# A change to a kernel

A Trainium2 kernel in raw Bass. Each change is traced through the code before it is run; then its result is given, and at the end why.

## The inputs

From the reference program:

~~~python
kernel_name = 'mk_hybrid_d1_jaxref_r4_f2c84c'
~~~

The reference program's inputs, by name, type and shape:

~~~text
L0_attn_a_X: float32 [4, 2048, 256]
L0_attn_a_q_proj: float32 [256, 256]
L0_attn_a_k_proj: float32 [256, 256]
L0_attn_a_v_proj: float32 [256, 256]
L0_attn_a_o_proj: float32 [256, 256]
L0_attn_b_W_k: float32 [256, 256]
L0_attn_b_W_v: float32 [256, 256]
L0_attn_b_W_c: float32 [256, 256]
L0_attn_b_leaky_key_beta: float32 [1, 16, 1, 1]
L0_attn_b_key_scale: float32 [1, 16, 1, 1]
L0_attn_b_v_coef: float32 [1, 16, 1, 1]
L0_attn_b_val_scale: float32 [1, 16, 1, 1]
L0_ffn_W_r: float32 [256, 256]
L0_ffn_W_k: float32 [256, 256]
L0_ffn_W_v: float32 [256, 256]
L0_ffn_mu_r: float32 [256]
L0_ffn_mu_k: float32 [256]
~~~

## The kernel

This version passes the check below. Parts that the changes do not touch are left out, as marked.

~~~python
from contextlib import ExitStack
import concourse.bass as bass
from concourse import mybir
F32 = mybir.dt.float32
BF16 = mybir.dt.bfloat16
I32 = mybir.dt.int32
ACT = mybir.ActivationFunctionType
ALU = mybir.AluOpType
AX_X = mybir.AxisListType.X
P = 128
B, S, D, H = 4, 2048, 256, 16
DK = D // H
KT = D // P
NT = S // P
CH = 512
NCH = S // CH
TB = CH // P
HG = 4
NHG = H // HG
HS = 32
EPS = 1e-5
# ... lines 22 to 34 left out
RSQRT_MAGIC = 0x5F3759DF
WQ, WK, WV, WO, FR, FK, FV, BK, BV, BC = range(10)
# ... lines 37 to 50 left out
GB = 3
# ... lines 52 to 54 left out
NP_BUF = 4
# ... lines 56 to 58 left out
    for i, bk in enumerate(BANKS):
# ... lines 60 to 69 left out
LAST_GROUP = [max(i // GB for st, _, _ in VALUE_SETS for i, u in st if u[0] == qc) for qc in range(NCH)]
TURN_GROUP = [min(g + 3, NG - 1) for g in LAST_GROUP]
LOADS = len(PART_RUNS) + 2
# ... lines 73 to 84 stand in the diff
    with ExitStack() as ctx:
        def sb(name, shape, dt=F32):
            return ctx.enter_context(nc.sbuf_tensor(name, shape, dt))
        def sem(name):
            return ctx.enter_context(nc.semaphore(name))
        part_d = {"A": nc.dram_tensor("part_a", (2, 3 * DK, H, S), BF16, kind="Internal").ap(),
                  "B": nc.dram_tensor("part_b", (1, 3 * DK, H, S), BF16, kind="Internal").ap()}
        rows_d = nc.dram_tensor("max_rows", (2, 3, HG * S), BF16, kind="Internal").ap()
        wT = sb("wT", [P, 10, KT, D])
        x_res = sb("x_res", [P, NT, D])
        xnT = sb("xnT", [P, KT, S + 4])
# ... lines 96 to 101 left out
        ident = sb("ident", [P, P])
# ... lines 103 to 105 left out
        head_sel = sb("head_sel", [P, KT, H], BF16)
# ... lines 107 to 111 left out
        decay = sb("decay", [P, KT])
        v_coef = sb("v_coef", [P, KT])
        mu = sb("mu", [P, 2, KT])
        ln_st = sb("ln_st", [P, TB, 6])
        ln_mv = sb("ln_mv", [P, TB, 2])
        nw_v = sb("nw_v", [P, P])
        nw_y = sb("nw_y", [P, P])
        nw_u = sb("nw_u", [P, P])
# ... lines 120 to 144 left out
        kT = high[:, 0:KT * S].rearrange("p (k n) -> p k n", k=KT)
        vT = high[:, KT * S:2 * KT * S].rearrange("p (k n) -> p k n", k=KT)
        w_nat = high[:, 0:10 * 512].rearrange("p (w m d) -> p w m d", w=10, m=KT)
        xnt_a = [o_tok[:, TB * i:TB * (i + 1), :] for i in range(2)]
        sq_k, sq_v = (o_tok[:, TB * i:TB * (i + 1), :].rearrange("p t d -> p (t d)") for i in range(2))
# ... lines 150 to 160 stand in the diff
        def tok_bank(bk0, tb):
            return ps[:, bk0 + tb // 2, (tb % 2) * D:(tb % 2 + 1) * D]
# ... lines 163 to 173 left out
        s_x = [sem(f"x_loaded{c}") for c in range(NCH)]
        s_dve = sem("vector_step")
        s_ln = {k: sem(f"ln_{k}_ready") for k in ("a", "ffn", "b")}
        s_lnT = {k: sem(f"ln_{k}_transposed") for k in ("a", "ffn", "b")}
        s_lnC = {k: sem(f"ln_{k}_channel_major") for k in ("a", "ffn", "b")}
# ... lines 179 to 185 stand in the diff
        s_nrm = sem("norms_in_psum")
        s_nmax = sem("norm_max")
        s_flc = sem("flag_column")
        s_flr = sem("flag_row")
        s_fl = sem("flags_ready")
# ... lines 191 to 193 left out
        s_res = sem("attention_residual")
# ... lines 195 to 203 left out
        s_x2 = sem("ffn_residual")
        s_kb = sem("b_keys_in_psum")
        s_kraw = sem("b_keys_copied")
        s_vb = sem("b_values_in_psum")
        s_vraw = sem("b_values_copied")
        s_scan = sem("b_keys_decayed")
        s_vd = sem("b_value_difference")
        s_vm = sem("b_values_mixed")
        s_kt = sem("b_keys_token_major")
        s_vt = sem("b_values_token_major")
        s_sqk = sem("b_key_squares")
        s_sqv = sem("b_value_squares")
        s_kn = sem("b_keys_normed")
        s_vall = sem("b_values_normed")
# ... lines 218 to 225 stand in the diff
        for a in "AB":
            att[a] = {n: sem(f"{n}_{a}") for n in (
                "kq0", "kq1", "scores", "probs", "p_free", "vst",
                "o_ev", "o_T", "o_free", "o_step", "mx_scores", "mx_used", "mx_col", "mx_T", "mx_step", "mx_row",
                "mx_dma")}
        def held(eng):
            eng.sem_inc(s_held, 1)
# ... lines 233 to 236 left out
        def _(sp):
# ... lines 238 to 253 left out
            def load_parts(a, u, hg, cols):
                for side, r, part, n in PART_RUNS:
                    src = part_d[a][(1 - side) if a == "A" else 0, part * DK:(part + n) * DK,
                                    bass.ds(hg * HG, HG), cols]
                    dst = stage[r * DK:(r + n) * DK, 2 * u + side, :].rearrange("e (j n) -> e j n", j=HG)[:, :, cols]
                    sp.dma_start(dst, src).then_inc(att[a][f"kq{u}"], 16)
# ... lines 260 to 283 left out
            def attend(a, b):
                with sp.Fori(0, NHG // 2) as g:
                    inst = b * NHG + g * 2
                    maxima_rows(a, 0, g * 2, inst)
                    load_group(a, 1, g * 2 + 1, inst + 1)
                    maxima_rows(a, 1, g * 2 + 1, inst + 1)
                    with sp.If(g < NHG // 2 - 1):
                        load_group(a, 0, at_most(g * 2 + 2, NHG - 1), inst + 2)
            def store_part(a, side, m, i, c, done):
                for r in range(3):
                    sp.dma_start(part_d[a][side, r * DK:(r + 1) * DK, m * (H // KT):(m + 1) * (H // KT),
                                           c * CH:(c + 1) * CH].rearrange("e h n -> h e n"),
                                 parts[i][:, r, :]).then_inc(done, 16)
            def load_x(b, c):
                sp.dma_start(x_res[:, TB * c:TB * (c + 1), :],
                             x_d[bass.ds(b, 1), c].rearrange("o p t d -> (o p) t d")).then_inc(s_x[c], 16)
            x_d = t["X"].rearrange("b (c t p) d -> b c p t d", p=P, t=TB)
            out_d = out.rearrange("b (c t p) d -> b c p t d", p=P, t=TB)
            for c in range(NCH):
                load_x(0, c)
# ... lines 304 to 315 stand in the diff
                sp.wait_ge(s_vraw, (b + 1) * NCH)
                sp.wait_ge(s_x2, b * 2 * NCH + NCH)
                held(sp)
# ... lines 319 to 329 stand in the diff
                for c in range(NCH):
                    sp.wait_ge(s_x2, b * 2 * NCH + NCH + c + 1)
                    sp.dma_start(out_d[bass.ds(b, 1), c].rearrange("o p t d -> (o p) t d"),
                                 x_res[:, TB * c:TB * (c + 1), :]).then_inc(s_out[c], 16)
# ... lines 334 to 336 left out
            for c in range(NCH):
                sp.wait_ge(s_out[c], B * 16)
        @block.gpsimd
        def _(pool):
            steps = [0]
            def step(ins):
                steps[0] += 1
                ins.then_inc(s_pool, 1)
            def settle():
                pool.wait_ge(s_pool, steps[0])
# ... lines 347 to 368 left out
            step(pool.affine_select(out=head_sel[:, :, :], in_=head_sel[:, :, :], compare_op=ALU.is_ge, fill=0.0,
                                    base=0, pattern=[[P, KT], [-DK, H]], channel_multiplier=1))
# ... lines 371 to 373 left out
            step(pool.affine_select(out=head_sel[:, :, :], in_=head_sel[:, :, :], compare_op=ALU.is_ge, fill=0.0,
                                    base=DK - 1, pattern=[[-P, KT], [DK, H]], channel_multiplier=-1))
            step(pool.affine_select(out=sel_ch[:, :], in_=sel_ch[:, :], compare_op=ALU.is_ge, fill=0.0,
                                    base=DK - 1, pattern=[[-1, D]], channel_multiplier=DK))
# ... lines 378 to 388 stand in the diff
                sm = att[a]
                for u in range(2):
                    inst = b * NHG + g * 2 + u
                    pool.wait_ge(sm["p_free"], (inst + 1) * NG)
                    held(pool)
                    pool.tensor_copy(
                        v_st[:, u, :, :, 0:DK],
                        v_all[:, :, bass.ds((g * 2 + u) * HG * DK, HG * DK)]
                        .rearrange("p t (j e) -> p t j e", j=HG)).then_inc(sm["vst"], 1)
            def mix(b, p):
                for c in range(NCH):
                    f = b * 2 * NCH + p * NCH + c
                    pool.wait_ge(s_lnC["ffn"], f + 1)
                    now, before = xnT[:, :, c * CH + 1:c * CH + 1 + CH], xnT[:, :, c * CH:c * CH + CH]
                    if c >= 1:
                        pool.wait_ge(s_xr, f)
                    pool.tensor_tensor(x_diff, now, before, ALU.subtract).then_inc(s_diff, 1)
                    pool.wait_ge(s_relu, f + 1)
                    pool.tensor_tensor(k_act, k_act, k_act, ALU.mult).then_inc(s_kact, 1)
# ... lines 408 to 417 stand in the diff
                    attend("A", b, g)
                mix(b, 0)
                for c in range(NCH):
                    e = b * NCH + c
                    pool.wait_ge(s_vraw, b * NCH + min(c + 2, NCH))
                    held(pool)
                    if c >= 1:
                        pool.wait_ge(s_vm, e)
# ... lines 426 to 441 left out
        def _(act):
            for i in range(10):
                act.wait_ge(s_wt_ps, i + 1)
                nc.scalar.copy(wT[:, i].rearrange("p k n -> p (k n)"), ps[:, i % 8, :]).then_inc(s_wt, 1)
# ... lines 446 to 449 left out
            nc.scalar.activation(head_row[:, 0:2, :], head_row[:, 0:2, :], ACT.Exp,
                                 scale=EXP_SCALING).then_inc(s_hp, 1)
# ... lines 452 to 464 stand in the diff
                        nc.scalar.activation(
# ... lines 466 to 471 stand in the diff
                def o_copy(c):
                    channel_major(oT, 0, s_oTp, f0 + c + 1, s_oTc)
                def b_inputs(c):
                    cols = slice(c * CH, (c + 1) * CH)
# ... lines 476 to 479 left out
                for c in range(NCH):
# ... lines 481 to 485 left out
                    nc.scalar.activation(k_act, ps[:, 0:2, :], ACT.Relu).then_inc(s_relu, 1)
                    act.wait_ge(s_rp, f + 1)
                    if c >= 1:
                        act.wait_ge(s_x2, f)
                    nc.scalar.activation(r_gate.rearrange("p t d -> p (t d)"), bank2(6),
                                         ACT.Sigmoid).then_inc(s_sig, 1)
# ... lines 492 to 500 stand in the diff
                        act.wait_ge(s_nrm, e)
                    for i in range(4):
                        act.wait_ge(s_qk, e * 4 + i + 1)
                        if c >= 1:
# ... lines 505 to 536 stand in the diff
            for a in "AB":
                pe.sem_inc(att[a]["p_free"], P_FREE_0)
            pe.wait_ge(s_const, 1)
            pe.wait_ge(s_w, 160)
            for i in range(10):
                if i >= 8:
                    pe.wait_ge(s_wt, i - 7)
                for kt in range(KT):
                    for m in range(KT):
                        last = pe.transpose(ps[:, i % 8, kt * D + m * P:kt * D + (m + 1) * P],
# ... lines 547 to 556 left out
            def to_channels(bk, src):
                for kt in range(KT):
                    for tb in range(TB):
                        last = pe.transpose(ps[:, bk + kt, tb * P:(tb + 1) * P], src[:, tb, kt * P:(kt + 1) * P],
                                            ident[:, :])
                return last
            def to_tokens(bk, src):
                for tb in range(TB):
                    for kt in range(KT):
                        last = pe.transpose(tok_bank(bk, tb)[:, kt * P:(kt + 1) * P],
                                            src[:, kt, tb * P:(tb + 1) * P], ident[:, :])
                return last
            def project_channels(bk, w, m, src):
                for kt in range(KT):
                    last = pe.matmul(ps[:, bk, :], wT[:, w, kt, m * P:(m + 1) * P], src[:, kt, :],
                                     start=(kt == 0), stop=(kt == KT - 1))
                return last
            def project_tokens(bk, w, src):
                for tb in range(TB):
                    for kt in range(KT):
                        last = pe.matmul(tok_bank(bk, tb), src[:, kt, tb * P:(tb + 1) * P], wT[:, w, kt, :],
                                         start=(kt == 0), stop=(kt == KT - 1))
                return last
            def row_maxima(a, u, j, n):
# ... lines 581 to 590 stand in the diff
                                         start=True, stop=True)
                        if diag:
                            last = pe.matmul(o[:, w - P:w], ident_b[:, :], mask_qk[a][:, :], start=False, stop=True,
                                             skip_group_check=True)
                    last.then_inc(sm["mx_scores"], 1)
                pe.wait_ge(sm["mx_col"], n + 1)
                pe.transpose(ps[0:NT, 6, 0:P], row_max[:, :], ident[:, :]).then_inc(sm["mx_T"], 1)
                pe.wait_ge(sm["mx_dma"], (n + 1) * 48)
            def attend(a, b):
# ... lines 600 to 658 left out
                with pe.Fori(0, NHG // 2) as g:
                    for u in range(2):
# ... lines 661 to 676 left out
                        for gi in range(NG):
                            ahead(gi)
                            products(u, inst, gi)
# ... lines 680 to 685 stand in the diff
                def o_turn(c):
                    pe.wait_ge(att["AB"[p]]["o_free"], ((b + 1) * NHG - 1) * NCH + c + 3)
                    if c >= 2:
                        pe.wait_ge(s_x2, f0 + c - 1)
                    to_channels(0, o_tok[:, TB * c:TB * (c + 1), :]).then_inc(s_oTp, 1)
                def o_project(c):
                    pe.wait_ge(s_oTc, f0 + c + 1)
                    if c >= 1:
                        pe.wait_ge(s_res, f0 + c)
                    project_tokens(2, WO if p == 0 else BC, oT).then_inc(s_oproj, 1)
# ... lines 696 to 732 left out
                for c in range(NCH):
# ... lines 734 to 740 left out
                        b_turn(c - 1)
                    ffn_out(c)
# ... lines 743 to 757 stand in the diff
                    xc = xnT[:, :, c * CH + 1:c * CH + 1 + CH]
                    pe.wait_ge(s_lnC["a"], e + 1)
# ... lines 760 to 766 stand in the diff
                        pe.wait_ge(s_vcopy, e)
                    project_tokens(6, WV, xc).then_inc(s_v, 1)
                    pe.wait_ge(s_h, e * 4 + 4)
                    if c + 1 < NCH:
                        pe.wait_ge(s_lnC["a"], e + 2)
                    else:
# ... lines 773 to 779 stand in the diff
                held(pe)
                pe.matmul(ps[0:1, 0, 0:H], fl_col[:, :], ident[0:H, 0:H], start=True, stop=True).then_inc(s_flr, 1)
                pe.wait_ge(s_fl, b + 1)
# ... lines 783 to 813 stand in the diff
        def _(dve):
            for a in "AB":
                dve.sem_inc(att[a]["o_free"], 2)
# ... lines 817 to 820 left out
            nc.vector.tensor_tensor(head_row[:, 2, :], head_row[:, 0, :], head_row[:, 0, :],
                                    ALU.mult).then_inc(s_hp, 1)
            dve.wait_ge(s_hp, 5)
            nc.vector.tensor_scalar(flags["B"][:, 0:H], head_row[:, 2, :], SAFE, None, ALU.is_gt)
# ... lines 825 to 827 left out
            nc.vector.tensor_scalar(flags["B"][:, H:H + NHG], fl_any[:, :], SAFE, None, ALU.is_gt)
            dve.wait_ge(s_hp_ps, 1)
            for kt in range(KT):
                nc.vector.tensor_copy(decay[:, kt:kt + 1], ps[:, 0, 2 * kt:2 * kt + 1])
                nc.vector.tensor_copy(v_coef[:, kt:kt + 1], ps[:, 0, 2 * kt + 1:2 * kt + 2])
# ... lines 833 to 881 stand in the diff
                    sm = att[a]
# ... lines 883 to 889 stand in the diff
                    nc.vector.tensor_tensor(row_max[:, :], pmax[:, 0, :], pmax[:, 1, :],
                                            ALU.max).then_inc(sm["mx_col"], 1)
                    dve.wait_ge(sm["mx_T"], n + 1)
                    mt = ps[0:NT, 6, 0:P]
                    nc.vector.tensor_scalar(m_part[0][:, :], mt, -1.0, None, ALU.mult).then_inc(sm["mx_step"], 1)
                    dve.wait_ge(sm["mx_step"], n * 3 + 1)
                    nc.vector.scalar_tensor_tensor(m_rest[:, :], mt, -1.0, m_part[0][:, :], ALU.mult,
                                                   ALU.subtract).then_inc(sm["mx_step"], 1)
# ... lines 898 to 902 left out
                def attend(a):
# ... lines 904 to 913 left out
                                    dve.sem_inc(sm["mx_used"], NMP)
# ... lines 915 to 918 left out
                            dve.sem_inc(sm["mx_used"], NMP * HG)
# ... lines 920 to 940 left out
                    with dve.Fori(0, NHG // 2) as g:
                        for u in range(2):
# ... lines 943 to 947 left out
                            else:
# ... lines 949 to 954 stand in the diff
                        return x_res[:, TB * c:TB * (c + 1), :].rearrange("p t d -> p (t d)")
                    def attention_residual(c):
                        dve.wait_ge(s_oproj, f0 + c + 1)
                        nc.vector.tensor_tensor(chunk(c), chunk(c), bank2(2), ALU.add).then_inc(s_res, 1)
                        dve.wait_ge(s_res, f0 + c + 1)
                        layernorm(c, "ffn", f0 + c, xnt[0], min(c, 1))
                    def token_shift(c):
                        f = f0 + c
                        dve.wait_ge(s_diff, f + 1)
                        before = xnT[:, :, c * CH:c * CH + CH]
# ... lines 965 to 974 left out
                    def ffn_residual(c):
# ... lines 976 to 979 left out
                        step(nc.vector.tensor_tensor(gate, gate, bank2(0), ALU.mult))
                        settle()
                        nc.vector.tensor_tensor(chunk(c), chunk(c), gate, ALU.add).then_inc(s_x2, 1)
                        dve.wait_ge(s_x2, f + 1)
# ... lines 984 to 1010 stand in the diff
                step(nc.vector.tensor_reduce(n_top[:, :], n_max[:, :, :], AX_X, ALU.max))
                settle()
                step(nc.vector.tensor_tensor(fl_prod[:, :], n_top[:, 0:1], n_top[:, 1:2], ALU.mult))
                settle()
                nc.vector.tensor_scalar(fl_col[:, :], fl_prod[:, :], 1.1 * SCALE["A"] ** 2, SAFE * SAFE, ALU.mult,
                                        ALU.is_gt).then_inc(s_flc, 1)
                dve.wait_ge(s_flr, b + 1)
                nc.vector.tensor_copy(flags["A"][:, 0:H], ps[0:1, 0, 0:H])
                step(nc.vector.tensor_reduce(fl_any[:, :], ps[0:1, 0, 0:H].rearrange("o (g j) -> o g j", j=HG), AX_X,
                                             ALU.max))
                settle()
                held(dve)
                nc.vector.tensor_copy(flags["A"][:, H:H + NHG], fl_any[:, :]).then_inc(s_fl, 1)
                dve.wait_ge(s_fl, b + 1)
# ... lines 1025 to 1055 stand in the diff
                    for side, (ready, sq) in enumerate(((s_sqk, sq_k), (s_sqv, sq_v))):
                        dve.wait_ge(ready, e + 1)
                        step(nc.vector.tensor_reduce(nw_v[:, side * nh:(side + 1) * nh],
                                                     sq.rearrange("p (g e) -> p g e", e=DK), AX_X, ALU.add))
# ... lines 1060 to 1073 left out
                    settle()
                    if c >= 1:
                        dve.wait_ge(s_knT, 2 * e)
# ... lines 1077 to 1093 stand in the diff
                    if c + 2 < NCH:
                        scan(c + 2)
# ... lines 1096 to 1126 left out
~~~

## The check

Each version is built for the chip and then run in the instruction-level simulator with its race detector on. The run must end, and the outputs must be finite and agree with the reference within bounds. A version can fail by a data race, a semaphore race, a deadlock, NaN or inf, wrong values, a read of memory that it has not written, or a refusal by the build. The simulator fills memory that was never written with NaN and refuses most reads of bytes that still belong to an earlier tile.

## Change 1, to the kernel above

~~~diff
--- before.py
+++ after.py
@@ -73,12 +73,14 @@
 LOADS_0 = NCH * len(PART_RUNS) + 2
 KQ0 = 16 * (LOADS_0 + (NHG // 2 - 1) * LOADS)
 assert NG % 2 == 0 and 2 * NG % NP_BUF == 0
+MAX_GB = 2
+MAX_BUF = 2 * GB // MAX_GB
 MAX_PIECES = []
 for _qb in range(NT):
     _n = _qb // TB + 1
-    MAX_PIECES.append((_qb, 0, min(_n, GB)))
-    if _n > GB:
-        MAX_PIECES.append((_qb, GB, _n - GB))
+    MAX_PIECES.append((_qb, 0, min(_n, MAX_GB)))
+    if _n > MAX_GB:
+        MAX_PIECES.append((_qb, MAX_GB, _n - MAX_GB))
 NMP = len(MAX_PIECES)
 DVE_STEPS = 1024
 def hybrid_kernel(nc, t, out):
@@ -150,11 +152,11 @@
         kn_tok = o_tok[:, 2 * TB:3 * TB, :]
         v_mix = o_tok[:, 3 * TB:4 * TB, :].rearrange("p t d -> p (t d)").rearrange("p (k n) -> p k n", k=KT)
         pf = probs[:, :, :].rearrange("p a n -> p (a n)")
-        parts = [pf[:, i * 768:(i + 1) * 768].bitcast(BF16).rearrange("p (r n) -> p r n", r=3) for i in range(4)]
+        parts = [pf[:, at:at + 768].bitcast(BF16).rearrange("p (r n) -> p r n", r=3) for at in (0, 768, 4608, 5376)]
+        oT = pf[:, 1536:2560].rearrange("p (k n) -> p k n", k=KT)
+        v_diff = oT
         rest = [pf[:, 3072 + i * CH:3072 + (i + 1) * CH] for i in range(2)]
-        oT = pf[:, 4096:5120].rearrange("p (k n) -> p k n", k=KT)
-        v_diff = oT
-        sq_b = [pf[:, 5120 + i * 256:5376 + i * 256].bitcast(BF16) for i in range(4)]
+        sq_b = [pf[:, at:at + 256].bitcast(BF16) for at in (2560, 2816, 4096, 4352)]
         ps = ctx.enter_context(nc.psum_tensor("ps", [P, 8, CH], F32))
         def bank2(i):
             return ps[:, i:i + 2, :].rearrange("p a n -> p (a n)")
@@ -179,7 +181,8 @@
         s_qk = sem("qk_in_psum")
         s_h = sem("qk_high_part")
         s_r1 = sem("qk_rest")
-        s_ml = sem("qk_low_parts")
+        s_mid = sem("qk_mid_part")
+        s_low = sem("qk_low_part")
         s_parts = [sem(f"qk_stored{i}") for i in range(4)]
         s_v = sem("v_in_psum")
         s_vcopy = sem("v_copied")
@@ -218,8 +221,9 @@
         s_knT = sem("b_keys_channel_major")
         s_hB = sem("b_key_high_part")
         s_r1B = sem("b_key_rest")
-        s_mlB = sem("b_key_low_parts")
-        s_partsB = [sem(f"b_key_stored{i}") for i in range(2)]
+        s_midB = sem("b_key_mid_part")
+        s_lowB = sem("b_key_low_part")
+        s_partsB = [sem(f"b_key_stored{i}") for i in range(4)]
         s_out = [sem(f"out_stored{c}") for c in range(NCH)]
         s_held = sem("wait_passed")
         att = {}
@@ -304,12 +308,17 @@
             with sp.Fori(0, B) as b:
                 load_rows("A", 0)
                 for c in range(NCH):
-                    for i in range(4):
-                        sp.wait_ge(s_ml, (b * NCH + c) * 8 + 2 * i + 2)
-                        store_part("A", i // 2, i % 2, i, c, s_parts[i])
-                    for i in range(4):
-                        sp.wait_ge(s_parts[i], (b * NCH + c + 1) * 48)
-                    load_parts("A", 0, 0, slice(c * CH, (c + 1) * CH))
+                    for m in range(KT):
+                        for side in range(2):
+                            i = 2 * m + side
+                            sp.wait_ge(s_low, (b * NCH + c) * 4 + i + 1)
+                            store_part("A", side, m, i, c, s_parts[i])
+                        if m == 0:
+                            for side in range(2):
+                                sp.wait_ge(s_parts[side], (b * NCH + c + 1) * 48)
+                            load_parts("A", 0, 0, slice(c * CH, (c + 1) * CH))
+                for i in range(4):
+                    sp.wait_ge(s_parts[i], (b + 1) * NCH * 48)
                 sp.wait_ge(s_fl, b + 1)
                 held(sp)
                 attend("A", b)
@@ -319,11 +328,14 @@
                 load_rows("B", 0)
                 for c in range(NCH):
                     for i in range(2):
-                        sp.wait_ge(s_mlB, (b * NCH + c) * 4 + 2 * i + 2)
-                        store_part("B", 0, i, 2 * (c % 2) + i, c, s_partsB[i])
-                    for i in range(2):
-                        sp.wait_ge(s_partsB[i], (b * NCH + c + 1) * 48)
-                    load_parts("B", 0, 0, slice(c * CH, (c + 1) * CH))
+                        sp.wait_ge(s_lowB, (b * NCH + c) * 2 + i + 1)
+                        buf = 2 * (c % 2) + i
+                        store_part("B", 0, i, buf, c, s_partsB[buf])
+                        if i == 0:
+                            sp.wait_ge(s_partsB[buf], (b * 2 + c // 2 + 1) * 48)
+                            load_parts("B", 0, 0, slice(c * CH, (c + 1) * CH))
+                for i in (1, 3):
+                    sp.wait_ge(s_partsB[i], (b + 1) * 96)
                 sp.wait_ge(s_vall, (b + 1) * NCH)
                 held(sp)
                 attend("B", b)
@@ -378,11 +390,8 @@
             step(pool.tensor_copy(ident_b[:, :], ident[:, :]))
             settle()
             pool.sem_inc(s_const, 1)
-            def low_parts(done, rest_ready, base, i, buf):
-                pool.wait_ge(rest_ready, base + i + 1)
-                held(pool)
-                pool.tensor_copy(parts[buf][:, 1, :], rest[i % 2]).then_inc(done, 1)
-                pool.wait_ge(done, 2 * (base + i) + 1)
+            def low_part(mid_ready, base, i, buf, done):
+                pool.wait_ge(mid_ready, base + i + 1)
                 pool.tensor_tensor(parts[buf][:, 2, :], rest[i % 2], parts[buf][:, 1, :],
                                    ALU.subtract).then_inc(done, 1)
             def attend(a, b, g):
@@ -408,10 +417,10 @@
             with pool.Fori(0, B) as b:
                 def low_keys(c):
                     for i in range(2):
-                        low_parts(s_mlB, s_r1B, (b * NCH + c) * 2, i, 2 * (c % 2) + i)
+                        low_part(s_midB, (b * NCH + c) * 2, i, 2 * (c % 2) + i, s_lowB)
                 for c in range(NCH):
                     for i in range(4):
-                        low_parts(s_ml, s_r1, (b * NCH + c) * 4, i, i)
+                        low_part(s_mid, (b * NCH + c) * 4, i, i, s_low)
                 pool.wait_ge(s_vcopy, (b + 1) * NCH)
                 held(pool)
                 with pool.Fori(0, NHG // 2) as g:
@@ -452,13 +461,19 @@
             def channel_major(dst, pair, ready, want, done):
                 act.wait_ge(ready, want)
                 nc.scalar.copy(dst, ps[:, pair:pair + 2, :]).then_inc(done, 1)
+            def mid_part(rest_ready, base, i, buf, done):
+                act.wait_ge(rest_ready, base + i + 1)
+                nc.scalar.copy(parts[buf][:, 1, :], rest[i % 2]).then_inc(done, 1)
             def ln_copy(kind, n, pair, dst):
                 channel_major(dst, pair, s_lnT[kind], n + 1, s_lnC[kind])
-            def attend(a, b, g):
+            def attend(a, b, g, stored):
                 sm = att[a]
                 for u in range(2):
                     inst = b * NHG + g * 2 + u
                     for gi, grp in enumerate(GROUPS):
+                        if u == 0 and gi == NP_BUF - 1:
+                            for done, want in stored:
+                                act.wait_ge(done, want)
                         act.wait_ge(sm["scores"], inst * NG + gi + 1)
                         act.wait_ge(sm["p_free"], P_FREE_0 + inst * NG + gi + 1 - NP_BUF)
                         w = len(grp) * CH
@@ -466,6 +481,11 @@
                             probs[:, (u * NG + gi) % NP_BUF, 0:w],
                             ps[:, GB * (gi % 2):GB * (gi % 2) + len(grp), :].rearrange("p a n -> p (a n)"),
                             ACT.Exp, scale=SCALE[a]).then_inc(sm["probs"], 1)
+            def b_squares(b, c):
+                act.wait_ge(s_kt, b * NCH + c + 1)
+                nc.scalar.activation(sq_k, bank2(2), ACT.Square).then_inc(s_sqk, 1)
+                act.wait_ge(s_vt, b * NCH + c + 1)
+                nc.scalar.activation(sq_v, bank2(0), ACT.Square).then_inc(s_sqv, 1)
             def mix(b, p):
                 f0 = b * 2 * NCH + p * NCH
                 e0 = b * NCH
@@ -492,9 +512,10 @@
                     if p == 0 and c >= 1:
                         b_inputs(c - 1)
                 if p == 0:
+                    b_squares(b, 0)
                     b_inputs(NCH - 1)
             with act.Fori(0, B) as b:
-                ln_copy("a", b * NCH, 0, xnT[:, :, 1:1 + CH])
+                ln_copy("a", b * NCH, 4, xnT[:, :, 1:1 + CH])
                 for c in range(NCH):
                     e = b * NCH + c
                     if c >= 1:
@@ -505,32 +526,39 @@
                             act.wait_ge(s_parts[i], e * 48)
                         nc.scalar.copy(parts[i][:, 0, :], ps[:, 2 + i, :])
                         nc.scalar.activation(sq_b[i], ps[:, 2 + i, :], ACT.Square).then_inc(s_h, 1)
+                        if i >= 1:
+                            mid_part(s_r1, e * 4, i - 1, i - 1, s_mid)
                     if c + 1 < NCH:
                         ln_copy("a", e + 1, 0, xnT[:, :, (c + 1) * CH + 1:(c + 2) * CH + 1])
+                    mid_part(s_r1, e * 4, 3, 3, s_mid)
                     act.wait_ge(s_v, e + 1)
                     nc.scalar.copy(v_all[:, TB * c:TB * (c + 1), :].rearrange("p t d -> p (t d)"),
                                    bank2(6)).then_inc(s_vcopy, 1)
-                act.wait_ge(s_fl, b + 1)
+                act.wait_ge(s_low, (b + 1) * NCH * 4)
                 held(act)
                 with act.Fori(0, NHG // 2) as g:
-                    attend("A", b, g)
+                    attend("A", b, g, [(s_parts[i], (b + 1) * NCH * 48) for i in (2, 3)])
                 mix(b, 0)
-                for c in range(NCH + 1):
+                for c in range(1, NCH + 2):
                     e = b * NCH + c
                     if c < NCH:
-                        act.wait_ge(s_kt, e + 1)
-                        nc.scalar.activation(sq_k, bank2(0), ACT.Square).then_inc(s_sqk, 1)
-                        act.wait_ge(s_vt, e + 1)
-                        nc.scalar.activation(sq_v, bank2(2), ACT.Square).then_inc(s_sqv, 1)
-                    if c >= 1:
-                        side = 2 * ((c - 1) % 2)
+                        b_squares(b, c)
+                    if c <= NCH:
+                        buf = 2 * ((c - 1) % 2)
                         for i in range(2):
                             act.wait_ge(s_knT, (e - 1) * 2 + i + 1)
                             if c >= 3:
-                                act.wait_ge(s_partsB[i], (e - 2) * 48)
-                            nc.scalar.copy(parts[side + i][:, 0, :], ps[:, 4 + side + i, :]).then_inc(s_hB, 1)
+                                act.wait_ge(s_partsB[buf + i], (b * 2 + (c - 1) // 2) * 48)
+                            nc.scalar.copy(parts[buf + i][:, 0, :], ps[:, 4 + buf + i, :]).then_inc(s_hB, 1)
+                    if c >= 2:
+                        for i in range(2):
+                            mid_part(s_r1B, (e - 2) * 2, i, 2 * (c % 2) + i, s_midB)
+                for i in range(2):
+                    act.wait_ge(s_partsB[i], (b + 1) * 96)
+                act.wait_ge(s_lowB, (b + 1) * NCH * 2)
+                held(act)
                 with act.Fori(0, NHG // 2) as g:
-                    attend("B", b, g)
+                    attend("B", b, g, [(s_partsB[i], (b + 1) * 96) for i in (2, 3)])
                 mix(b, 1)
         @block.tensor
         def _(pe):
@@ -581,10 +609,10 @@
                 sm = att[a]
                 kk, qq = (stage[0:KROWS, 2 * u + s, j * S:(j + 1) * S] for s in range(2))
                 for i, (qb, b0, nb) in enumerate(MAX_PIECES):
-                    if i >= 2:
-                        pe.wait_ge(sm["mx_used"], n * NMP + i - 1)
+                    if i >= MAX_BUF:
+                        pe.wait_ge(sm["mx_used"], n * NMP + i + 1 - MAX_BUF)
                     for bk in range(b0, b0 + nb):
-                        o = ps[:, GB * (i % 2) + bk - b0, :]
+                        o = ps[:, MAX_GB * (i % MAX_BUF) + bk - b0, :]
                         w = min(CH, (qb + 1) * P - bk * CH)
                         diag = (bk == qb // TB)
                         last = pe.matmul(o[:, 0:w], qq[:, qb * P:(qb + 1) * P], kk[:, bk * CH:bk * CH + w],
@@ -680,6 +708,20 @@
                             for qc in range(NCH):
                                 if gi == TURN_GROUP[qc]:
                                     turn(inst, qc)
+            def b_tokens(b, c):
+                e = b * NCH + c
+                pe.wait_ge(s_scan, e + 1)
+                if c == 0:
+                    pe.wait_ge(s_res, b * 2 * NCH + NCH)
+                else:
+                    pe.wait_ge(s_kn, e)
+                to_tokens(2, kT[:, :, c * CH:(c + 1) * CH]).then_inc(s_kt, 1)
+                pe.wait_ge(s_vm, e + 1)
+                if c == 0:
+                    pe.wait_ge(s_x2, b * 2 * NCH + NCH)
+                else:
+                    pe.wait_ge(s_vall, e)
+                to_tokens(0, v_mix).then_inc(s_vt, 1)
             def mix(b, p):
                 f0 = b * 2 * NCH + p * NCH
                 e0 = b * NCH
@@ -743,15 +785,18 @@
                     if p == 0 and c >= 1:
                         b_project(c - 1)
                 if p == 0:
+                    b_tokens(b, 0)
                     b_turn(NCH - 1)
                     b_project(NCH - 1)
             with pe.Fori(0, B) as b:
                 def a_turn(c):
                     e = b * NCH + c
                     pe.wait_ge(s_ln["a"], e + 1)
+                    if c == 1:
+                        pe.wait_ge(s_r1, e * 4 - 3)
                     if c >= 2:
                         pe.wait_ge(s_nmax, e - 1)
-                    to_channels(0, xnt_a[c % 2]).then_inc(s_lnT["a"], 1)
+                    to_channels(0 if c else 4, xnt_a[c % 2]).then_inc(s_lnT["a"], 1)
                 a_turn(0)
                 for c in range(NCH):
                     e = b * NCH + c
@@ -760,7 +805,7 @@
                     for i in range(4):
                         if c >= 1:
                             pe.wait_ge(s_r1, (e - 1) * 4 + i + 1)
-                        project_channels(2 + i, WQ + i // 2, i % 2, xc).then_inc(s_qk, 1)
+                        project_channels(2 + i, WQ + i % 2, i // 2, xc).then_inc(s_qk, 1)
                     if c + 1 < NCH:
                         a_turn(c + 1)
                     if c >= 1:
@@ -773,7 +818,7 @@
                         pe.wait_ge(s_nmax, e)
                     for side in range(2):
                         for kt in range(KT):
-                            last = pe.matmul(ps[0:H, side, :], head_sel[:, kt, :], sq_b[side * 2 + kt],
+                            last = pe.matmul(ps[0:H, side, :], head_sel[:, kt, :], sq_b[2 * kt + side],
                                              start=(kt == 0), stop=(kt == KT - 1))
                     last.then_inc(s_nrm, 1)
                 pe.wait_ge(s_flc, b + 1)
@@ -783,31 +828,21 @@
                 held(pe)
                 attend("A", b)
                 mix(b, 0)
-                for c in range(NCH + 1):
+                for c in range(1, NCH + 1):
                     e = b * NCH + c
                     if c < NCH:
-                        pe.wait_ge(s_scan, e + 1)
-                        if c == 0:
-                            pe.wait_ge(s_x2, b * 2 * NCH + NCH)
-                        else:
-                            pe.wait_ge(s_kn, e)
-                        to_tokens(0, kT[:, :, c * CH:(c + 1) * CH]).then_inc(s_kt, 1)
-                        pe.wait_ge(s_vm, e + 1)
-                        if c >= 1:
-                            pe.wait_ge(s_vall, e)
-                        to_tokens(2, v_mix).then_inc(s_vt, 1)
-                    if c >= 1:
-                        pe.wait_ge(s_kn, e)
-                        if c == 1:
-                            pe.wait_ge(s_vraw, (b + 1) * NCH)
-                        for kt in range(KT):
-                            if c >= 3:
-                                pe.wait_ge(s_r1B, (e - 3) * 2 + kt + 1)
-                            bk = 4 + 2 * ((c - 1) % 2) + kt
-                            for tb in range(TB):
-                                last = pe.transpose(ps[:, bk, tb * P:(tb + 1) * P],
-                                                    kn_tok[:, tb, kt * P:(kt + 1) * P], ident[:, :])
-                            last.then_inc(s_knT, 1)
+                        b_tokens(b, c)
+                    pe.wait_ge(s_kn, e)
+                    if c == 1:
+                        pe.wait_ge(s_vraw, (b + 1) * NCH)
+                    for kt in range(KT):
+                        if c >= 3:
+                            pe.wait_ge(s_r1B, (e - 3) * 2 + kt + 1)
+                        bk = 4 + 2 * ((c - 1) % 2) + kt
+                        for tb in range(TB):
+                            last = pe.transpose(ps[:, bk, tb * P:(tb + 1) * P],
+                                                kn_tok[:, tb, kt * P:(kt + 1) * P], ident[:, :])
+                        last.then_inc(s_knT, 1)
                 attend("B", b)
                 mix(b, 1)
         @block.vector
@@ -833,49 +868,56 @@
             nc.vector.tensor_copy(scale_row[:, :, :].rearrange("p k h -> p (k h)"),
                                   ps[:, 1, 0:2 * H]).then_inc(s_setup, 1)
             dve.wait_ge(s_setup, 1)
+            steps, base = [0], [0]
+            def step(ins):
+                steps[0] += 1
+                ins.then_inc(s_dve, 1)
+            def settle():
+                dve.wait_ge(s_dve, base[0] + steps[0])
+            def rsqrt(n):
+                v, y, w = nw_v[:, 0:n], nw_y[:, 0:n], nw_u[:, 0:n]
+                step(nc.vector.tensor_scalar(y.bitcast(I32), v.bitcast(I32), 1, None, ALU.arith_shift_right))
+                settle()
+                step(nc.vector.tensor_scalar(y.bitcast(I32), y.bitcast(I32), -1.0, float(RSQRT_MAGIC), ALU.mult,
+                                             ALU.add))
+                settle()
+                for _ in range(3):
+                    step(nc.vector.tensor_tensor(w, y, y, ALU.mult))
+                    settle()
+                    step(nc.vector.scalar_tensor_tensor(w, w, -0.5, v, ALU.mult, ALU.mult))
+                    settle()
+                    step(nc.vector.scalar_tensor_tensor(y, w, 1.5, y, ALU.add, ALU.mult))
+                    settle()
+            def layernorm(c, kind, n, dst, before):
+                for tb in range(TB):
+                    step(nc.vector.bn_stats(ln_st[:, tb, :], x_res[:, TB * c + tb, :]))
+                settle()
+                held(dve)
+                for tb in range(TB):
+                    step(nc.vector.bn_aggr(ln_mv[:, tb, :], ln_st[:, tb, :]))
+                settle()
+                step(nc.vector.tensor_scalar(nw_v[:, 0:TB], ln_mv[:, :, 1], EPS, None, ALU.add))
+                settle()
+                rsqrt(TB)
+                if before:
+                    dve.wait_ge(s_lnT[kind], n + 1 - before)
+                for tb in range(TB):
+                    last = nc.vector.tensor_scalar(dst[:, tb, :], x_res[:, TB * c + tb, :],
+                                                   ln_mv[:, tb, 0:1], nw_y[:, tb:tb + 1], ALU.subtract, ALU.mult)
+                last.then_inc(s_ln[kind], 1)
+                dve.wait_ge(s_ln[kind], n + 1)
+            def a_layernorm(b, c):
+                dve.wait_ge(s_x[c], (b + 1) * 16)
+                layernorm(c, "a", b * NCH + c, xnt_a[c % 2], 2 if c >= 2 else 0)
+            for c in range(2):
+                a_layernorm(0, c)
+            steps_before = steps[0]
             with dve.Fori(0, B) as b:
-                steps = [0]
-                def step(ins):
-                    steps[0] += 1
-                    ins.then_inc(s_dve, 1)
-                def settle():
-                    dve.wait_ge(s_dve, b * DVE_STEPS + steps[0])
-                def rsqrt(n):
-                    v, y, w = nw_v[:, 0:n], nw_y[:, 0:n], nw_u[:, 0:n]
-                    step(nc.vector.tensor_scalar(y.bitcast(I32), v.bitcast(I32), 1, None, ALU.arith_shift_right))
-                    settle()
-                    step(nc.vector.tensor_scalar(y.bitcast(I32), y.bitcast(I32), -1.0, float(RSQRT_MAGIC), ALU.mult,
-                                                 ALU.add))
-                    settle()
-                    for _ in range(3):
-                        step(nc.vector.tensor_tensor(w, y, y, ALU.mult))
-                        settle()
-                        step(nc.vector.scalar_tensor_tensor(w, w, -0.5, v, ALU.mult, ALU.mult))
-                        settle()
-                        step(nc.vector.scalar_tensor_tensor(y, w, 1.5, y, ALU.add, ALU.mult))
-                        settle()
-                def layernorm(c, kind, n, dst, before):
-                    for tb in range(TB):
-                        step(nc.vector.bn_stats(ln_st[:, tb, :], x_res[:, TB * c + tb, :]))
-                    settle()
-                    held(dve)
-                    for tb in range(TB):
-                        step(nc.vector.bn_aggr(ln_mv[:, tb, :], ln_st[:, tb, :]))
-                    settle()
-                    step(nc.vector.tensor_scalar(nw_v[:, 0:TB], ln_mv[:, :, 1], EPS, None, ALU.add))
-                    settle()
-                    rsqrt(TB)
-                    if before:
-                        dve.wait_ge(s_lnT[kind], n + 1 - before)
-                    for tb in range(TB):
-                        last = nc.vector.tensor_scalar(dst[:, tb, :], x_res[:, TB * c + tb, :],
-                                                       ln_mv[:, tb, 0:1], nw_y[:, tb:tb + 1], ALU.subtract, ALU.mult)
-                    last.then_inc(s_ln[kind], 1)
-                    dve.wait_ge(s_ln[kind], n + 1)
+                steps[0], base[0] = 0, b * DVE_STEPS + steps_before
                 def split_rest(bk, buf, high_ready, base, i, done, low_done, low_before):
                     dve.wait_ge(high_ready, base + i + 1)
                     if low_before:
-                        dve.wait_ge(low_done, 2 * (base + i) - 2)
+                        dve.wait_ge(low_done, base + i - 1)
                     nc.vector.tensor_tensor(rest[i % 2], ps[:, bk, :], parts[buf][:, 0, :],
                                             ALU.subtract).then_inc(done, 1)
                 def row_maxima(a, n):
@@ -883,7 +925,8 @@
                     for i, (qb, b0, nb) in enumerate(MAX_PIECES):
                         dve.wait_ge(sm["mx_scores"], n * NMP + i + 1)
                         w = min((b0 + nb) * CH, (qb + 1) * P) - b0 * CH
-                        src = ps[:, GB * (i % 2):GB * (i % 2) + nb, :].rearrange("p a n -> p (a n)")[:, 0:w]
+                        at = MAX_GB * (i % MAX_BUF)
+                        src = ps[:, at:at + nb, :].rearrange("p a n -> p (a n)")[:, 0:w]
                         nc.vector.tensor_reduce(pmax[:, 1 if b0 else 0, qb:qb + 1], src, AX_X,
                                                 ALU.max).then_inc(sm["mx_used"], 1)
                     dve.wait_ge(sm["mx_used"], (n + 1) * NMP)
@@ -949,6 +992,31 @@
                                 with dve.If(g < NHG // 2 - 1):
                                     begin(at_most(hg + 1, NHG - 1))
                             output(hg, NCH - 1)
+                def scan(c):
+                    e = b * NCH + c
+                    cols = slice(c * CH, (c + 1) * CH)
+                    dve.wait_ge(s_kraw, e + 1)
+                    if c >= 1:
+                        dve.wait_ge(s_scan, e)
+                    for kt in range(KT):
+                        last = nc.vector.tensor_tensor_scan(
+                            kT[:, kt, cols], decay[:, kt:kt + 1].to_broadcast([P, CH]), kT[:, kt, cols],
+                            0.0 if c == 0 else kT[:, kt, c * CH - 1:c * CH], ALU.mult, ALU.add)
+                    last.then_inc(s_scan, 1)
+                def mix_values(c):
+                    e = b * NCH + c
+                    dve.wait_ge(s_vd, e + 1)
+                    if c >= 1:
+                        dve.wait_ge(s_vt, e)
+                    n = CH if c + 1 < NCH else CH - 1
+                    for kt in range(KT):
+                        last = nc.vector.scalar_tensor_tensor(
+                            v_mix[:, kt, 0:n], v_diff[:, kt, 0:n], v_coef[:, kt:kt + 1],
+                            vT[:, kt, c * CH + 1:c * CH + 1 + n], ALU.mult, ALU.add)
+                        if n < CH:
+                            last = nc.vector.tensor_scalar(v_mix[:, kt, n:CH], v_diff[:, kt, n:CH],
+                                                           v_coef[:, kt:kt + 1], None, ALU.mult)
+                    last.then_inc(s_vm, 1)
                 def mix(p):
                     f0 = b * 2 * NCH + p * NCH
                     def chunk(c):
@@ -984,27 +1052,33 @@
                     def b_layernorm(c):
                         layernorm(c, "b", b * NCH + c, xnt[1], min(c, 1))
                     attention_residual(0)
-                    attention_residual(1)
                     for c in range(NCH):
                         token_shift(c)
                         if p == 0 and c >= 1:
                             b_layernorm(c - 1)
-                        if 2 <= c + 1 < NCH:
+                        if c + 1 < NCH:
                             attention_residual(c + 1)
+                        elif p == 0:
+                            scan(0)
+                            scan(1)
+                            mix_values(0)
+                        else:
+                            now = steps[0]
+                            with dve.If(b < B - 1):
+                                for n in range(2):
+                                    a_layernorm(b + 1, n)
+                                held(dve)
+                            with dve.Else():
+                                dve.sem_inc(s_dve, steps[0] - now)
                         ffn_residual(c)
                     if p == 0:
                         b_layernorm(NCH - 1)
-                def a_layernorm(c):
-                    dve.wait_ge(s_x[c], (b + 1) * 16)
-                    layernorm(c, "a", b * NCH + c, xnt_a[c % 2], 2 if c >= 2 else 0)
-                a_layernorm(0)
-                a_layernorm(1)
                 for c in range(NCH):
                     e = b * NCH + c
                     for i in range(4):
-                        split_rest(2 + i, i, s_h, e * 4, i, s_r1, s_ml, low_before=(c >= 1 or i >= 2))
+                        split_rest(2 + i, i, s_h, e * 4, i, s_r1, s_low, low_before=(c >= 1 or i >= 2))
                     if c + 2 < NCH:
-                        a_layernorm(c + 2)
+                        a_layernorm(b, c + 2)
                     dve.wait_ge(s_nrm, e + 1)
                     nc.vector.tensor_reduce(n_max[:, :, c:c + 1], ps[0:H, 0:2, :], AX_X, ALU.max).then_inc(s_nmax, 1)
                 dve.wait_ge(s_nmax, (b + 1) * NCH)
@@ -1025,31 +1099,6 @@
                 held(dve)
                 attend("A")
                 mix(0)
-                def scan(c):
-                    e = b * NCH + c
-                    cols = slice(c * CH, (c + 1) * CH)
-                    dve.wait_ge(s_kraw, e + 1)
-                    if c >= 1:
-                        dve.wait_ge(s_scan, e)
-                    for kt in range(KT):
-                        last = nc.vector.tensor_tensor_scan(
-                            kT[:, kt, cols], decay[:, kt:kt + 1].to_broadcast([P, CH]), kT[:, kt, cols],
-                            0.0 if c == 0 else kT[:, kt, c * CH - 1:c * CH], ALU.mult, ALU.add)
-                    last.then_inc(s_scan, 1)
-                def mix_values(c):
-                    e = b * NCH + c
-                    dve.wait_ge(s_vd, e + 1)
-                    if c >= 1:
-                        dve.wait_ge(s_vt, e)
-                    n = CH if c + 1 < NCH else CH - 1
-                    for kt in range(KT):
-                        last = nc.vector.scalar_tensor_tensor(
-                            v_mix[:, kt, 0:n], v_diff[:, kt, 0:n], v_coef[:, kt:kt + 1],
-                            vT[:, kt, c * CH + 1:c * CH + 1 + n], ALU.mult, ALU.add)
-                        if n < CH:
-                            last = nc.vector.tensor_scalar(v_mix[:, kt, n:CH], v_diff[:, kt, n:CH],
-                                                           v_coef[:, kt:kt + 1], None, ALU.mult)
-                    last.then_inc(s_vm, 1)
                 def norm(c):
                     e = b * NCH + c
                     nh = TB * H
@@ -1077,17 +1126,14 @@
                     for side, (dst, done) in enumerate(((kn_tok, s_kn), (v_all[:, TB * c:TB * (c + 1), :], s_vall))):
                         last = nc.vector.tensor_tensor(
                             dst.rearrange("p t (h e) -> p (t h) e", e=DK),
-                            bank2(2 * side).rearrange("p (g e) -> p g e", e=DK),
+                            bank2(2 - 2 * side).rearrange("p (g e) -> p g e", e=DK),
                             nw_y[:, side * nh:(side + 1) * nh].unsqueeze(2).to_broadcast([P, nh, DK]), ALU.mult)
                         last.then_inc(done, 1)
                 def split_keys(c):
                     e = b * NCH + c
                     buf = 2 * (c % 2)
                     for i in range(2):
-                        split_rest(4 + buf + i, buf + i, s_hB, e * 2, i, s_r1B, s_mlB, low_before=(c >= 1))
-                scan(0)
-                mix_values(0)
-                scan(1)
+                        split_rest(4 + buf + i, buf + i, s_hB, e * 2, i, s_r1B, s_lowB, low_before=(c >= 1))
                 mix_values(1)
                 for c in range(NCH):
                     norm(c)
~~~

### Trace

1. Hunks in order.
   - Constants: MAX_GB=2, MAX_BUF=3, and a new MAX_PIECES.
   - Views of `pf`: parts at 0, 768, 4608, 5376; oT and v_diff at 1536; sq_b at 2560, 2816, 4096, 4352.
   - Semaphores: s_mid/s_low and s_midB/s_lowB replace s_ml/s_mlB; s_partsB grows to 4.
   - SP: stores ordered by m, loads issued after m=0.
   - Pool: only the low part. ACT: mid_part, b_squares, `stored` waits, first A transpose read from pair 4.
   - PE: maxima banks, b_tokens, a_turn banks, qk order, norm operands, B loop from 1.
   - DVE: helpers hoisted, two a_layernorms before the loop and in `If(b < B - 1)`, scan/mix_values inside mix(0), bank2(2 - 2*side), split waits.

2. `pf` has 4*1536 = 6144 floats. Parts take 0-1536 (buffer 0) and 4608-6144 (buffer 3). oT takes 1536-2560, sq_b 2560-3072, rest 3072-4096, sq_b 4096-4608. They tile exactly with no overlap. Each sq_b is 256 floats = 512 BF16.

3. Maxima pieces. qb 0-7 give one piece; qb 8-11 give (0,2),(2,1); qb 12-15 give (0,2),(2,2). NMP=16+8=24.
   - Banks are 2*(i%3), plus 1 for a second block: 0-5, leaving 6 to the maxima transpose.
   - Piece 3 waits n*24+1, so piece 0 was reduced. Piece 23 waits n*24+21, so piece 20 was. DVE uses the same `at`, and `pmax[:, 1 ...]` still gets the second half.
   - The Else counts use NMP. The pmax initialisation and the entry guard are left out; columns 8-11 of slot 1 are now written rather than relied on.

4. A's index map. `project_channels(2 + i, WQ + i % 2, i // 2, xc)` makes i=2m+side; SP stores with the same i, and the norms read `sq_b[2 * kt + side]`. All agree.

5. A's split, chunk e. ACT copies high(i), DVE makes r1(i), ACT copies mid(i), Pool makes low(i).
   - Can rest[i%2] be overwritten early? DVE waits s_low >= base+i-1, which is low(i-2); that followed s_mid, so both readers are done.
   - Can it lock? Split 2 needs low(0), whose mid(0) comes after high(1). Split 3 needs low(1), whose mid(1) comes after high(2). Both highs need only s_qk.
   - mid(3) stands behind ln_copy(e+1), which needs layernorm c+1. DVE did that one iteration sooner, or before the batch for c+1=1. Split 1 of the next chunk needs base+0, low 3 of this chunk, which is reachable.
   - Part reuse: high(i) waits `s_parts[i], e * 48`; mid and low follow it.

6. Early load in A. Group 0 is heads 0-3, and m=0 covers heads 0-7 of both sides. SP waits parts 0 and 1 at (b*4+c+1)*48 = 48 on the first trip, 192 at c=3. Heads from 8 follow the final waits at (b+1)*192.
   - Probabilities over parts 0,1: scores follow kq0 loads, which SP issues after those waits.
   - Buffer 3 is first written at u=0, gi=3, exactly where `stored` waits for 2,3.
   - rest in buffer 2 closes by ACT's `act.wait_ge(s_low, (b + 1) * NCH * 4)`. sq_b was read by PE matmuls, and matmuls complete in program order before the scores.

7. Next batch's layernorm in mix(1), c=3. It writes o_tok blocks 0,1. attention_residual(3) came at c=2 and waited for s_oproj, hence all four o_turns, so no reader remains.
   - Its s_x wait needs SP to reload chunks 0,1 before ffn_residual(3). If SP loaded only after storing chunk 3, this would be a cycle. The deciding lines 334-336 are left out; the store loop waits s_x2 per chunk, but the reload's place is not printed.
   - Counting: a layernorm has 4+4+1+2+9 = 20 steps, so steps_before=40; base is b*1024+40. Else adds 40, matching If. Only DVE waits on s_dve, and later waits need the full sum. The top-up at the batch's end is unprinted.

8. PSUM for that overlap. ffn_residual(3) reads banks 0,1 while a_turn(0) writes 4,5, and ACT reads pair 4. Are 4,5 free? s_ln["a"] follows token_shift(3), which follows s_diff, which follows the FFN channel copies.
   - Bank 2's last residual is complete too. a_turn(1) goes to bank 0 after `s_r1 >= e*4-3`: e=1 gives 1, and DVE issues that only after ffn_residual ended with its s_x2 wait.
   - Banks 4,5 are reused by qk only after s_lnC["a"]. In batch 0 the setup waits before bank 4 lie in left-out lines; head_row's Exp on ACT follows the ten weight copies.

9. B's first tokens. DVE at mix(0), c=3 runs scan(0), scan(1), mix_values(0), then ffn_residual(3).
   - scan(1) needs s_kraw 2, which ACT's b_inputs(1) gives at c=2.
   - mix_values(0) needs Pool's v_diff(0) after mix, whose last relu does not need ffn_residual(3).
   - v_mix is o_tok block 3, already turned. v_diff over oT follows `s_lnC["ffn"]`, hence o_project(3).
   - PE: keys go to bank 2 after s_res, values to bank 0 after s_x2; ffn_out(3) was issued before. norm reads bank 2 for keys, bank 0 for values, matching. ACT's b_squares(0) precedes b_inputs(3), and nothing in tokens(0) needs b_inputs(3): Pool needs s_vraw 2 only. No cycle.

10. B's splitting. ACT at c does squares(c), high(c-1), mid(c-2).
   - Buffers: c=2 gives 0, c=5 gives 2. s_partsB at c=3 waits (2b+1)*48 on 0,1, and at c=4 the same on 2,3. Right counts.
   - split_keys(1) needs low(0), so mid(0), so squares(2), so norm(1), mix_values(2) and v_diff(2). Pool must therefore make v_diff(2) before low_keys(0). A Pool loop calling low_keys(c-1) just after v_diff(c) would lock; calling c-2 would not. Those lines, 426-441, are left out and decide this.
   - PE knT at c=3 waits chunk 0's r1B, at c=4 chunk 1's: both precede.

11. B's early load. At c=3 it follows low 0 only, while r1B i=1 may still read bank 7. Maxima use bank 6 and banks 0-5; output in 7 needs probabilities, and ACT waits all of s_lowB and s_partsB[0,1] first. SP's waits for 1,3 at (b+1)*96, plus inner waits on 0,2, cover all stores before group 1.

12. Printed lines show no fault. The riskiest new access is the next batch's transpose beside ffn_residual(3), closed by `to_channels(0 if c else 4, ...)` and the s_r1 wait. What remains is deadlock through Pool's unseen order or SP's reload. The forecast is a pass, with deadlock second.

Verdict before the run: it passes the check (chance of passing: 73 in 100).

### Result

The version passed the check.

## Why change 1 passed

A near version failed with a semaphore race:

~~~text
SemaphoreRace: SP (I-618) increments semaphore 174:b_key_stored1 from 144 to 160 and is not ordered after Activation (I-2349)'s wait for it >= 144, which can be met by SP (I-596) (incremented it to 112), SP (I-597) (incremented it to 128), SP (I-598) (incremented it to 144) and also by SP (I-597) (incremented it to 128), SP (I-598) (incremented it to 144) and this update: on hardware the wait may pass after either.
~~~

From that version to this one:

~~~diff
--- before.py
+++ after.py
@@ -224,5 +224,5 @@
         s_midB = sem("b_key_mid_part")
         s_lowB = sem("b_key_low_part")
-        s_partsB = [sem(f"b_key_stored{i}") for i in range(2)]
+        s_partsB = [sem(f"b_key_stored{i}") for i in range(4)]
         s_out = [sem(f"out_stored{c}") for c in range(NCH)]
         s_held = sem("wait_passed")
@@ -330,9 +330,11 @@
                     for i in range(2):
                         sp.wait_ge(s_lowB, (b * NCH + c) * 2 + i + 1)
-                        store_part("B", 0, i, 2 * (c % 2) + i, c, s_partsB[i])
+                        buf = 2 * (c % 2) + i
+                        store_part("B", 0, i, buf, c, s_partsB[buf])
                         if i == 0:
-                            sp.wait_ge(s_partsB[0], (b * NCH + c + 1) * 48)
+                            sp.wait_ge(s_partsB[buf], (b * 2 + c // 2 + 1) * 48)
                             load_parts("B", 0, 0, slice(c * CH, (c + 1) * CH))
-                sp.wait_ge(s_partsB[1], (b + 1) * NCH * 48)
+                for i in (1, 3):
+                    sp.wait_ge(s_partsB[i], (b + 1) * 96)
                 sp.wait_ge(s_vall, (b + 1) * NCH)
                 held(sp)
@@ -547,5 +549,5 @@
                             act.wait_ge(s_knT, (e - 1) * 2 + i + 1)
                             if c >= 3:
-                                act.wait_ge(s_partsB[i], (e - 2) * 48)
+                                act.wait_ge(s_partsB[buf + i], (b * 2 + (c - 1) // 2) * 48)
                             nc.scalar.copy(parts[buf + i][:, 0, :], ps[:, 4 + buf + i, :]).then_inc(s_hB, 1)
                     if c >= 2:
@@ -553,9 +555,9 @@
                             mid_part(s_r1B, (e - 2) * 2, i, 2 * (c % 2) + i, s_midB)
                 for i in range(2):
-                    act.wait_ge(s_partsB[i], (b + 1) * NCH * 48 - 48)
+                    act.wait_ge(s_partsB[i], (b + 1) * 96)
                 act.wait_ge(s_lowB, (b + 1) * NCH * 2)
                 held(act)
                 with act.Fori(0, NHG // 2) as g:
-                    attend("B", b, g, [(s_partsB[i], (b + 1) * NCH * 48) for i in range(2)])
+                    attend("B", b, g, [(s_partsB[i], (b + 1) * 96) for i in (2, 3)])
                 mix(b, 1)
         @block.tensor
~~~

The easiest thing to break was the count of B key stores. SP no longer waits for both halves of a chunk before the next one. It waits only for the `i == 0` buffer, so the `i == 1` stores of two chunks can be in flight together.

In the near version both used `s_partsB[1]`. Chunk 2's three stores take it from 96 to 144, and chunk 3's first store adds 144 to 160. Activation's wait for `(b + 1) * NCH * 48 - 48`, 144 in the first batch, could also be met with chunk 3's 16 in place of one of chunk 2's. The message names exactly these increments.

The passing version has `store_part("B", 0, i, buf, c, s_partsB[buf])`. Buffer 1 carries chunks 0 and 2, buffer 3 carries chunks 1 and 3. A buffer's second store needs `s_lowB` of that chunk, whose high part Activation copies only after waiting for the first store. Each semaphore therefore has one chunk in flight, and the end waits are full totals, `(b + 1) * 96`.

The old kernel waited for both `s_partsB[i]` each chunk. The rule comes from the message; the Trainium skill's DMA page agrees: one semaphore per in-flight slot, since a later DMA's completions can fill the count.

On a chip. No chip run of this version is shown, and a pass in the simulator leaves that open.

The trace in hindsight. The forecast was right. Step 10 came nearest: "Right counts" holds, 48 for buffers 0 and 1 at c=3 and for 2 and 3 at c=4 in the first batch. It tested the values but never asked whether two stores share a semaphore, so the risk the near version shows went unnamed, and step 12 ranked another one first.
One sentence is false as written: step 5's "Both highs need only s_qk" holds only for the first chunk. From c=1 on, high(i) also waits for `s_parts[i], e * 48`, as the same step says under part reuse. Those are the previous chunk's stores, so the absence of a cycle there still stands.
Recounted: 24 pieces, 20 steps per layernorm, 40 before the loop.
Step 10 left Pool's order open and step 7 SP's reload; the pass settles that neither deadlocks in the simulator. Step 7's "Only DVE waits on s_dve" fits the printed lines, but some lines are left out. Step 3's pmax initialisation, step 8's bank 4 history and step 11's "output in 7" also rest on left-out lines.

To carry over. When a change drops a per-chunk wait on DMA stores, list for each completion semaphore which stores can be in flight together. Check that every wait is a total that only its own stores can meet, as well as that the number is right.
